# A change to a kernel

A Trainium2 kernel in Tile. Each change is traced through the code before it is run; then its result is given, and at the end why.

## The inputs

From the reference program:

~~~python
kernel_name = 'mk_seq_preln_d2_jaxref_r4_0e266a'
~~~

The reference program's inputs, by name, type and shape:

~~~text
L0_attn_x: float32 [1, 4096, 256]
L0_attn_Wk: float32 [64, 256]
L0_attn_Wv: float32 [64, 256]
L0_attn_Wq: float32 [64, 256]
L0_attn_fast_alpha: float32 []
L0_attn_slow_alpha: float32 []
L0_attn_nm_w1: float32 [128, 64]
L0_attn_nm_b1: float32 [128]
L0_attn_nm_w2: float32 [64, 128]
L0_attn_nm_b2: float32 [64]
L0_attn_ir_w1: float32 [64, 256]
L0_attn_ir_b1: float32 [64]
L0_attn_ir_w2: float32 [1, 64]
L0_attn_ir_b2: float32 [1]
L0_attn_pw: float32 [3, 256]
L0_attn_Wo: float32 [256, 64]
L0_attn_norm_w: float32 [64]
L0_ffn_w_router: float32 [256, 8]
L0_ffn_w1: float32 [8, 256, 1024]
L0_ffn_b1: float32 [8, 1024]
L0_ffn_w2: float32 [8, 1024, 256]
L0_ffn_b2: float32 [8, 256]
L1_attn_time_decay: float32 [256]
L1_attn_time_first: float32 [256]
L1_attn_W_tm: float32 [256, 768]
L1_attn_g1: float32 [256]
L1_attn_b1: float32 [256]
L1_attn_tmk: float32 [1, 1, 256]
L1_attn_tmv: float32 [1, 1, 256]
L1_attn_tmr: float32 [1, 1, 256]
L1_attn_W_cm: float32 [256, 1024]
L1_attn_W_cp: float32 [1024, 256]
L1_attn_g2: float32 [256]
L1_attn_b2: float32 [256]
L1_attn_cmk: float32 [1, 1, 256]
L1_attn_cmr: float32 [1, 1, 256]
L1_ffn_w1_w: float32 [1024, 256]
L1_ffn_w1_s: float32 [1024]
L1_ffn_w2_w: float32 [1024, 256]
L1_ffn_w2_s: float32 [1024]
L1_ffn_h1_w: float32 [1024, 1024]
L1_ffn_h1_s: float32 [1024]
L1_ffn_h2_w: float32 [1024, 1024]
L1_ffn_h2_s: float32 [1024]
L1_ffn_w3_w: float32 [256, 1024]
L1_ffn_w3_s: float32 [256]
~~~

## The kernel

This version passes the check below. Parts that the changes do not touch are left out, as marked.

~~~python
from contextlib import ExitStack
import concourse.bass as bass
import concourse.tile as tile
from concourse import mybir
from concourse.masks import make_identity
from concourse._compat import with_exitstack
F32 = mybir.dt.float32
I32 = mybir.dt.int32
F32R = mybir.dt.float32r
AF = mybir.ActivationFunctionType
ALU = mybir.AluOpType
AX = mybir.AxisListType
P = 128
S = 4096
D = 256
# ... lines 16 to 30 left out
for _name, _w in [
    ("alpha", 2), ("ir_b1", 1), ("ir_b2", 1), ("nm_b1", 1), ("nm_b2", 1), ("norm_w", 1),
    ("b1e", NE * FF // P), ("wd", 2), ("wu", 2), ("g1", 2), ("b1", 2), ("g2", 2), ("b2", 2),
    ("tm", 6), ("cmk", 2), ("cmr", 2), ("s1", 8), ("s2", 8), ("sh1", 8), ("sh2", 8), ("s3", D),
# ... lines 35 to 39 left out
def mk_seq_kernel(ctx: ExitStack, tc: tile.TileContext, a: dict, out: bass.AP):
# ... lines 41 to 69 left out
        o, _ = _COLS[name]
        return vec[:rows, o + i : o + i + 1]
    def cols(name):
        o, w = _COLS[name]
        return vec[:, o : o + w]
# ... lines 75 to 84 left out
    for o, nm in ((0, "WkT"), (DS, "WqT"), (2 * DS, "WvT"), (3 * DS, "pwT")):
# ... lines 86 to 90 left out
    for o, nm in ((0, "WvT"), (DS, "ir_w1T")):
# ... lines 92 to 95 left out
    o, _ = _COLS["ir_b1"]
# ... lines 97 to 112 left out
    def bcast(ap, shape):
        return ap.to_broadcast(shape)
    class Plan:
        def __init__(self, steps=()):
            self.steps = list(steps)
        def at(self, time, rank, step):
            self.steps.append((time, rank, len(self.steps), step))
        def run(self):
            for _, _, _, step in sorted(self.steps, key=lambda s: s[:3]):
                step()
    MIX, OUT, FEED, REST = range(4)
# ... lines 124 to 150 left out
    NF = FF // P
    a1 = ctx_a.enter_context(tc.tile_pool(name="a1", bufs=1))
    a2 = ctx_a.enter_context(tc.tile_pool(name="a2", bufs=2))
    al = cols("alpha")
# ... lines 155 to 164 left out
    with tc.tile_pool(name="pow", bufs=1) as tmp:
# ... lines 166 to 170 left out
        first = tmp.tile([P, P + 1], F32, name="first")
        nc.gpsimd.memset(first, 0.0)
        nc.gpsimd.memset(first[:, 0:1], 1.0)
        for f in range(2):
# ... lines 175 to 187 left out
            nc.vector.tensor_tensor_scan(pw, ab, first, 0.0, ALU.mult, ALU.add)
# ... lines 189 to 195 left out
    before = ac.tile([P, NE, NE], F32, name="before")
# ... lines 197 to 221 left out
    for r in range(2 * NE * S // (8 * P)):
        d, r = (xe_d, ys_d)[r * 8 * P // (NE * S)], r % (NE * S // (8 * P))
        nc.sync.dma_start(
            out=d[r * 8 * P : (r + 1) * 8 * P, :].rearrange("(p r) d -> p r d", r=8),
            in_=bcast(zero.unsqueeze(1), [P, 8, D]),
# ... lines 227 to 258 left out
        base=0, channel_multiplier=-1,
# ... lines 260 to 270 left out
    memory = {"ns": None, "n": 0}
    def moments(b, z, key, i):
# ... lines 273 to 277 left out
    def root(out, x, scale, eps):
        nc.vector.tensor_scalar(out, x, scale, eps, ALU.mult, ALU.add)
# ... lines 280 to 292 left out
    def project(b):
        z = zs[b]
        y = {}
        def mom(i):
            moments(b, y, "ln0", i)
        def roots():
            y["rs"] = a2.tile([P, NT], F32, tag="ln0_rs", name=f"ln0_rs_{b}")
            root(y["rs"], y["mv"][:, :, 1], 1.0, LN_EPS)
        def norm(i):
# ... lines 302 to 304 left out
        def flip(c):
            flipped(y, c, f"xnT_{b}")
        def keep(c):
# ... lines 308 to 359 left out
        def gates():
# ... lines 361 to 364 left out
            nc.vector.tensor_tensor(kd, us, bcast(ndec.unsqueeze(1), [P, NT, 2]), ALU.mult)
# ... lines 366 to 375 left out
        def keys():
            kq = z["KQ"] = KQ[b % 2]
            nc.vector.tensor_tensor(
                kq[:, :, 0, :], y["kq"][:, :, 0, :], bcast(y["rn"][:, :, 0:1], [P, NT, DS]),
                ALU.mult,
            )
        def queries():
            nc.vector.tensor_tensor(
                z["KQ"][:, :, 2:, :], bcast(y["kq"][:, :, 1:2, :], [P, NT, 2, DS]),
                bcast(y["rn"][:, :, 1:2].unsqueeze(3), [P, NT, 2, DS]), ALU.mult,
            )
        def ends():
            z["ke"] = a2.tile([P, NT, 2, DS], F32, tag="ke", name=f"ke_{b}", bufs=3)
            nc.vector.tensor_tensor(
                z["ke"], bcast(z["KQ"][:, :, 0:1, :], [P, NT, 2, DS]),
                bcast(kend.unsqueeze(1).unsqueeze(3), [P, NT, 2, DS]), ALU.mult,
            )
        def starts():
            ly = z["LY"] = a2.tile([P, NT, 2, 2, P], F32, tag="LY0", name=f"LY0_{b}")
            nc.vector.tensor_tensor(
                ly[:, :, :, 1, :DS], bcast(z["KQ"][:, :, 0:1, :], [P, NT, 2, DS]),
                bcast(y["kd"].unsqueeze(3), [P, NT, 2, DS]), ALU.mult,
            )
        def values():
            nc.vector.tensor_tensor(
                z["LY"][:, :, :, 1, DS:], bcast(z["v"].unsqueeze(2), [P, NT, 2, DS]),
                bcast(z["us"].unsqueeze(3), [P, NT, 2, DS]), ALU.mult,
            )
        def logits():
# ... lines 405 to 408 left out
            nc.vector.tensor_tensor(z["pr"], lg, bcast(mx.unsqueeze(2), [P, NT, 3]), ALU.subtract)
        def exps():
            nc.scalar.activation(z["pr"], z["pr"], AF.Exp)
        def shares():
# ... lines 413 to 416 left out
            nc.vector.tensor_tensor(pr, pr, bcast(sm.unsqueeze(2), [P, NT, 3]), ALU.mult)
            z["cr"] = a2.tile([P, NT, 2], F32, tag="cr", name=f"cr_{b}", bufs=4)
            nc.vector.tensor_tensor(
                z["cr"], pr[:, :, 0:2], bcast(al.unsqueeze(1), [P, NT, 2]), ALU.mult
            )
        def overlaps():
# ... lines 423 to 427 left out
            nc.vector.tensor_tensor(
                cw, z["pr"][:, :, 0:2], bcast(oma.unsqueeze(1), [P, NT, 2]), ALU.mult
            )
            nc.vector.tensor_tensor(cw, cw, bcast(qd.unsqueeze(2), [P, NT, 2]), ALU.mult)
        for t, rank, fn in (
            *((-42 + i / 2, REST, lambda i=i: mom(i)) for i in range(NT)), (-40.5, REST, roots),
            *((-38 + i / 2, REST, lambda i=i: norm(i)) for i in range(NT)),
            (-34, MIX, lambda: flip(0)), (-33.5, REST, lambda: keep(0)),
            (-33, MIX, lambda: flip(1)), (-32.5, REST, lambda: keep(1)),
            (-31, MIX, lambda: tokens_(0)), (-30.5, REST, lambda: keep_tokens(0)),
            (-30, MIX, lambda: tokens_(1)), (-29.5, REST, lambda: keep_tokens(1)),
            (-29, MIX, features), (-29, REST, squares), (-28.5, REST, keep_values),
            (-28, REST, gelus), (-27.25, REST, keep_gate),
            (-27.5, REST, norms), (-27, REST, logits), (-25, REST, keys), (-24, REST, queries),
            (-26, MIX, target1), (-25.5, REST, keep_target1), (-25, MIX, importance),
            (-24.5, REST, gates), (-24, MIX, target2), (-23.5, REST, keep_target2),
# ... lines 444 to 446 left out
        ):
            plan.at(4 * PACE * b + t, rank, fn)
    def factors(b, i):
# ... lines 450 to 452 left out
        def flip():
# ... lines 454 to 459 left out
        def keep():
# ... lines 461 to 471 left out
        def lower():
# ... lines 473 to 478 left out
            nc.vector.tensor_tensor(y["G"], bcast(y["pg"][:, 1:2, :], [P, 2, P]), cmask, ALU.mult)
# ... lines 480 to 559 left out
        for t, rank, fn in (
            (-13, MIX, flip), (-12.75, OUT, keep), (-12.5, OUT, decayed), (-9, MIX, gram),
            (-8.75, OUT, lower), (-6, MIX, lambda: turn(0)), (-5.75, OUT, lambda: keep_turn(0)),
            (26, MIX, flip_d), (26.25, OUT, keep_d), (31, MIX, write), (31.25, OUT, keep_write),
            (33, MIX, carry), (33.25, OUT, keep_carry), (34, MIX, read),
        ):
            plan.at(PACE * (NT * b + i) + t, rank, fn)
        for j in range(7):
            t = PACE * (NT * b + i) + 4 * j
            for f in range(2):
                plan.at(t + f / 2, FEED, lambda j=j, f=f: factor(j, f))
            plan.at(t + 1, OUT, lambda j=j: keep_factor(j))
            if j < 5:
                plan.at(t + 2.5, MIX, lambda j=j: turn(j + 1))
                plan.at(t + 2.75, OUT, lambda j=j: keep_turn(j + 1))
    def finish(b):
# ... lines 576 to 583 left out
        def scaled():
            y["o2"] = a1.tile([P, NT, 2, DS], F32, tag="o2", name=f"o2_{b}")
            nc.vector.tensor_tensor(
                y["o2"], z["pP"], bcast(z["cr"].unsqueeze(3), [P, NT, 2, DS]), ALU.mult
# ... lines 588 to 594 left out
        def spread():
            y["ub"] = a1.tile([P, NT, DS], F32, tag="ub", name=f"ub_{b}")
            nc.scalar.copy(y["ub"], bcast(y["er"].unsqueeze(2), [P, NT, DS]))
# ... lines 598 to 601 left out
        def updates():
            y["d0"] = a1.tile([DS, TB], F32, tag="d0", name=f"d0_{b}")
            nc.scalar.activation(y["d0"], y["pu"], AF.Identity, scale=-0.1, bias=one[:DS])
            y["d1"] = a1.tile([DS, TB], F32, tag="d1", name=f"d1_{b}")
            nc.vector.scalar_tensor_tensor(y["d1"], y["pu"], 0.1, z["nuT"], ALU.mult, ALU.mult)
        def neural():
            ns = z["ns"] = a2.tile([DS, TB], F32, tag="ns", name=f"ns_{b}")
            last = memory["ns"]
            nc.vector.tensor_tensor_scan(
                ns, y["d0"], y["d1"], 0.0 if last is None else last[:, TB - 1 : TB],
# ... lines 612 to 614 left out
        def reads():
            w2 = a1.tile([P, NT, 2, DS], F32, tag="w2", name=f"w2_{b}")
            nc.vector.tensor_tensor(
                w2, z["W"], bcast(z["cw"].unsqueeze(3), [P, NT, 2, DS]), ALU.mult
# ... lines 619 to 630 left out
        def add_neural():
            on = y["on"] = a1.tile([P, NT, DS], F32, tag="on", name=f"on_{b}")
            nc.vector.tensor_tensor(
                on, y["pn"], bcast(z["pr"][:, :, 2:3], [P, NT, DS]), ALU.mult
# ... lines 635 to 642 left out
        def norm_o():
            nc.vector.tensor_tensor(
                y["o"], y["o"], bcast(y["rm"].unsqueeze(2), [P, NT, DS]), ALU.mult
            )
        def flip_o():
            y["po"] = psb([DS, TB], f"po_{b}")
            for i in range(NT):
                nc.tensor.transpose(y["po"][:, i * P : (i + 1) * P], y["o"][:, i, :], ident)
        def keep_o():
            y["oT"] = a1.tile([DS, TB], F32, tag="oT", name=f"oT_{b}")
            nc.scalar.activation(
                y["oT"], y["po"], AF.Identity, scale=col("norm_w", rows=DS)
# ... lines 655 to 666 left out
        for t, rank, fn in (
            (56, REST, errors), (56.5, REST, offsets), (57, REST, squares), (57.5, REST, scaled),
            (59.5, REST, surprise), (61.5, REST, spread), (60.5, REST, reads), (61.5, REST, reads2),
            (63, MIX, flip_u), (63.5, REST, updates),
            (65, REST, neural), (68, MIX, flip_n), (68.5, REST, add_neural), (70, REST, squares_o),
            (71, REST, roots_o), (73, REST, norm_o), (75, MIX, flip_o), (75.5, REST, keep_o),
            (77, MIX, lambda: out_(0)), (77.5, REST, lambda: add_out(0)),
            (78, MIX, lambda: out_(1)), (78.5, REST, lambda: add_out(1)),
        ):
            plan.at(4 * PACE * b + t, rank, fn)
    def route(b):
# ... lines 678 to 680 left out
        def mom(i):
            moments(b, y, "ln1", i)
# ... lines 683 to 686 left out
        def roots():
            y["rs"] = a2.tile([P, NT], F32, tag="ln1_rs", name=f"ln1_rs_{b}")
            root(y["rs"], y["mv"][:, :, 1], 1.0, LN_EPS)
        def norm(i):
# ... lines 691 to 693 left out
        def flip(c):
            flipped(y, c, f"xr_{b}")
        def keep(c):
# ... lines 697 to 707 left out
        def below():
# ... lines 709 to 711 left out
            nc.vector.tensor_tensor(
                y["pr"], y["pl"], bcast(mx.unsqueeze(2), [P, NT, NE]), ALU.subtract
# ... lines 714 to 716 left out
        def probs():
# ... lines 718 to 721 left out
            nc.vector.tensor_tensor(pr, pr, bcast(sm.unsqueeze(2), [P, NT, NE]), ALU.mult)
            y["pj"], y["pi"] = bcast(pr.unsqueeze(2), sh), bcast(pr.unsqueeze(3), sh)
        def equal():
            y["eq"] = a1.tile(sh, F32, tag="eq", name=f"eq_{b}")
            nc.vector.tensor_tensor(y["eq"], y["pj"], y["pi"], ALU.is_equal)
            nc.vector.tensor_tensor(y["eq"], y["eq"], bcast(before.unsqueeze(1), sh), ALU.mult)
# ... lines 728 to 745 left out
        def places():
# ... lines 747 to 752 left out
            nc.vector.tensor_tensor(
                sp, sel[:, :, bs, :], bcast(pos.unsqueeze(1), [P, 2, NT, NE]), ALU.mult
# ... lines 755 to 773 left out
            after = a2.tile([P, 2 * NT], F32, tag="after", name=f"after_{b}")
# ... lines 775 to 782 left out
        def entries():
            sn = [P, NSLOT, 2 * NT]
            y["en"] = a1.tile(sn, F32, tag="en", name=f"en_{b}")
            nc.vector.tensor_tensor(
                y["en"], bcast(y["nr"].unsqueeze(1), sn), bcast(sid.unsqueeze(2), sn), ALU.is_equal
            )
            nc.vector.tensor_tensor(
                y["en"], y["en"],
                bcast(y["sf"].rearrange("p q i -> p (q i)").unsqueeze(1), sn), ALU.mult,
# ... lines 792 to 806 left out
        def gates():
            sg = a2.tile([P, 2, NT, NE], F32, tag="sp", name=f"sg_{b}")
            nc.vector.tensor_tensor(
                sg, sel[:, :, bs, :], bcast(y["pr"].unsqueeze(1), [P, 2, NT, NE]), ALU.mult
            )
            nc.vector.tensor_reduce(gate[:, :, bs], sg, AX.X, ALU.add)
        for t, rank, fn in (
            *((i / 2, REST, lambda i=i: mom(i)) for i in range(NT)), (1.5, REST, roots),
            *((3.5 + i / 2, REST, lambda i=i: norm(i)) for i in range(NT)),
            (6, MIX, lambda: flip(0)), (6.5, REST, lambda: keep(0)),
            (7, MIX, lambda: flip(1)), (7.5, REST, lambda: keep(1)),
            (9, MIX, logits), (9.5, REST, below), (12, REST, exps), (14, REST, probs),
            (15, REST, equal), (16, REST, ranks), (17, REST, chosen), (19, MIX, counts),
            (19.5, REST, places), (20.5, REST, lambda: sends(0)), (21.5, REST, lambda: sends(1)),
            (20.5, REST, firsts), (22, MIX, count_firsts), (22.5, REST, numbers), (23.5, REST, entries),
            (24.5, REST, table), (25, REST, gates),
        ):
            plan.at(4 * PACE * b + (ROUTE if b < NB - 1 else LAST) + t, rank, fn)
    def full_slots():
        y = {}
        def pick():
            sh, n = [P, NFULL, NE * NFULL], NE * NFULL
            full = a1.tile([P, NE, NFULL], F32, tag="full", name="full")
            nc.vector.tensor_tensor(full, bcast(run.unsqueeze(2), [P, NE, NFULL]), offs, ALU.subtract)
            nc.vector.tensor_scalar(full, full, float(SL), None, ALU.is_ge)
            full = full.rearrange("p e j -> p (e j)")
            rank = a1.tile([P, n], F32, tag="frank", name="frank")
            nc.vector.tensor_tensor_scan(rank, ones[:, :n], full, 0.0, ALU.mult, ALU.add)
            nc.vector.tensor_tensor(rank, rank, full, ALU.mult)
            at = a1.tile(sh, F32, tag="fat", name="fat")
            nc.vector.tensor_tensor(
                at, bcast(rank.unsqueeze(1), sh), bcast(sid[:, 1 : NFULL + 1].unsqueeze(2), sh),
                ALU.is_equal,
            )
            nc.vector.tensor_tensor(
                at, at, bcast(offs.rearrange("p e j -> p (e j)").unsqueeze(1), sh), ALU.mult
# ... lines 843 to 847 left out
            nc.vector.tensor_tensor(
                ge, bcast(y["off"][0:1].unsqueeze(2), [1, NFULL, NE]),
                bcast(ebase[0:1].unsqueeze(1), [1, NFULL, NE]), ALU.is_ge,
# ... lines 851 to 878 left out
        for t, rank, fn in (
            (25.2, REST, pick), (25.3, MIX, turn), (26, REST, marks), (26.5, MIX, before_),
            (27, REST, without),
        ):
            plan.at(4 * PACE * FULL + ROUTE + t, rank, fn)
    def gelu(out, x, bias):
        nc.scalar.activation(out, x, AF.Gelu_apprx_tanh, bias=bias)
    def full_slot(k, ups, downs):
        z = {}
        def tokens():
            z["e"] = nc.values_load(expk[0:1, k : k + 1], engines=[on.SP], min_val=0, max_val=NE - 1)
            z["row"] = nc.values_load(
                offk[0:1, k : k + 1], engines=[on.SP], min_val=0, max_val=NE * S - SL
            )
            if k < 2:
                if k == 0:
                    early["xg"] = a1.tile([P, NT, D], F32, tag="xn", name="xg_f")
                z["xg"] = early["xg"][:, NS2 * k : NS2 * (k + 1), :]
            else:
                z["xg"] = a1.tile([P, NS2, D], F32, tag=("vh", "hn")[k - 2], name=f"xg_f{k}")
            nc.sync.dma_start(
                out=z["xg"], in_=xe_d[bass.ds(z["row"], SL), :].rearrange("(i p) d -> p i d", p=P)
            )
        def fetch():
            z["w1"] = a2.tile([P, 2, FF], F32, tag="LY0", name=f"w1_f{k}")
            nc.sync.dma_start(
                out=z["w1"], in_=a["w1"][bass.ds(z["e"], 1)].rearrange("e (c p) h -> p (e c) h", p=P)
            )
            z["b1"] = me.tile([P, NF], F32, tag="b1", name=f"b1_f{k}", bufs=2)
            nc.sync.dma_start(out=z["b1"], in_=a["vecs"][:, bass.ds(z["e"] * NF + OB1, NF)])
            z["b2"] = me.tile([P, D], F32, tag="b2", name=f"b2_f{k}", bufs=2)
            nc.sync.dma_start(
                out=z["b2"], in_=a["b2"][bass.ds(z["e"], 1), :].to_broadcast([P, D])
            )
# ... lines 913 to 918 left out
        def flip():
# ... lines 920 to 925 left out
        def keep():
# ... lines 927 to 951 left out
        def store():
# ... lines 953 to 955 left out
        plan.at(FULL_AT, REST, tokens)
        if k == 0:
            plan.at(FULL_AT + 0.1, REST, fetch)
            plan.at(FULL_AT + 0.2, REST, fetch2)
        plan.at(ups[0] - 2, MIX, flip)
        plan.at(ups[0] - 1.5, OUT, keep)
        du, dd = (ups[1] - ups[0]) / NF, (downs[1] - downs[0]) / NF
        for h in range(NF):
            plan.at(ups[0] + du * h, FEED, lambda h=h: up(h))
            plan.at(ups[0] + du * (h + 1), OUT, lambda h=h: keep_up(h))
        for i in range(NS2):
            for q in range(NF // 2):
                plan.at(downs[0] + dd * (4 * i + q), FEED, lambda i=i, q=q: down(i, q))
            plan.at(downs[0] + dd * (4 * i + 4), OUT, lambda i=i: add(i))
        plan.at(downs[1] + 0.1, REST, store)
        return fetch, fetch2
    def table_end():
# ... lines 973 to 976 left out
        po = psb([1, NREST], "po_t")
        nc.tensor.matmul(po, ones[:, 0:1], slots[:, :NREST], start=True, stop=True)
        off = a1.tile([1, NREST], F32, tag="toff", name="off")
        nc.vector.tensor_copy(off, po)
# ... lines 981 to 983 left out
        nc.vector.tensor_tensor(
            ge, bcast(off.unsqueeze(2), sn), bcast(ebase[0:1].unsqueeze(1), sn), ALU.is_ge
# ... lines 986 to 993 left out
    NREST = NSLOT - NFULL
# ... lines 995 to 997 left out
    at = (
        ((END - 25, END - 17), (END - 17, END - 5)), ((END - 5, END + 3), (END + 3, END + 12.5)),
        ((END + 13, END + 21), (END + 21, END + 29)), ((END + 29, END + 37), (END + 37, END + 45)),
    )
# ... lines 1002 to 1020 left out
    FFW = (
        ("w1r", "w1T", 2, FF), ("w2r", "w2T", 2, FF), ("h1r", "h1T", NF, FF), ("h2r", "h2T", NF, FF),
        ("w3r", "w3T", NF, D),
    )
    CH = 1024
    flag = moe_c.tile([P, 1], F32, name="flag")
    flagi = moe_c.tile([1, 1], I32, name="flagi")
    FFP = [(nm, src, j, CH // n, n) for nm, src, k, n in FFW for j in range(0, k, CH // n)]
    odd = mt.tile([P, len(FFP)], F32, name="odd", bufs=1)
    def ff_check(plan, time, q):
        nm, src, j, kc, n = FFP[q]
        z = {}
        def load():
            z["t"] = mt.tile([P, kc, n], F32, tag="fft", name=f"fft_{q}", bufs=1)
            nc.sync.dma_start(
                out=z["t"], in_=a[src][j * P : (j + kc) * P, :].rearrange("(c p) n -> p c n", p=P)
            )
        def differences():
            r = mt.tile([P, kc, n], F32R, tag="ffr", name=f"ffr_{q}", bufs=1)
            nc.vector.tensor_copy(r, z["t"])
            nc.vector.tensor_tensor(z["t"], z["t"], r.bitcast(F32), ALU.not_equal)
            nc.vector.tensor_reduce(
                odd[:, q : q + 1], z["t"].rearrange("p c n -> p (c n)"), AX.X, ALU.max
            )
        for k, step in ((0, load), (9.5, differences)):
            plan.at(time + k, REST, step)
    def ff_flag():
        nc.vector.tensor_reduce(flag, odd, AX.X, ALU.max)
        pfl = psc([1, P], "pfl")
        nc.tensor.transpose(pfl, flag, ident)
        nc.vector.tensor_reduce(flag[0:1, :], pfl, AX.X, ALU.max)
        nc.vector.tensor_copy(flagi, flag[0:1, :])
    w_tm = rw.tile([P, 2, 3 * D], F32, name="w_tm")
# ... lines 1054 to 1060 stand in the diff
        turn, t = t // TURN, t % TURN
        for (t0, at0), (t1, at1) in zip(AMONG, AMONG[1:]):
            if t0 <= t < t1:
                return 13 * SLOT + 3 * SLOT * turn + at0 + (at1 - at0) * (t - t0) / (t1 - t0)
    def experts(slots, last):
        plan = Plan()
        s0 = slots[0]
        def slot(s):
            z = {}
            def fetch():
                e = nc.values_load(expi[0:1, s : s + 1], engines=[on.SP], min_val=0, max_val=NE - 1)
                z["row"] = nc.values_load(
                    offi[0:1, s : s + 1], engines=[on.Pool], min_val=0, max_val=NE * S - SL
                )
                z["xg"] = mt.tile([P, NS2, D], F32, tag="xg", name=f"xg_{s}", bufs=3)
                nc.gpsimd.dma_start(
                    out=z["xg"],
                    in_=xe_d[bass.ds(z["row"], SL), :].rearrange("(i p) d -> p i d", p=P),
                )
                z["w1"] = mw.tile([P, 2, FF], F32, tag="w1", name=f"w1_{s}")
                nc.sync.dma_start(
                    out=z["w1"], in_=a["w1"][bass.ds(e, 1)].rearrange("e (c p) h -> p (e c) h", p=P)
                )
                z["b1"] = mw.tile([P, NF], F32, tag="b1", name=f"b1_{s}", bufs=3)
                nc.sync.dma_start(out=z["b1"], in_=a["vecs"][:, bass.ds(e * NF + OB1, NF)])
                z["e"] = e
                z["b2"] = mw.tile([P, D], F32, tag="b2", name=f"b2_{s}", bufs=3)
                nc.sync.dma_start(out=z["b2"], in_=a["b2"][bass.ds(e, 1), :].to_broadcast([P, D]))
            def fetch2():
                z["w2"] = mw.tile([P, NF, D], F32, tag="w2", name=f"w2_{s}")
                nc.sync.dma_start(
                    out=z["w2"],
                    in_=a["w2"][bass.ds(z["e"], 1)].rearrange("e (c p) n -> p (e c) n", p=P),
                )
            def flip():
# ... lines 1096 to 1102 left out
            def keep():
# ... lines 1104 to 1128 left out
            def store():
# ... lines 1130 to 1133 left out
            plan.at(base - SLOT - NF + 0.5 if s > s0 + 1 else s - s0 - 20, REST, fetch)
            plan.at(base - 0.1 if s > s0 + 1 else s - s0 - 20, REST, fetch2)
            plan.at(base - NF + 0.5, MIX, flip)
            plan.at(base - NF + 1, OUT, keep)
            for h in range(NF):
                plan.at(base + h, FEED, lambda h=h: up(h))
                plan.at(base + h + 1, OUT, lambda h=h: keep_up(h))
            base += SLOT + (NF if s < last else 0)
            for i in range(NS2):
                for k in range(NF // 2):
                    plan.at(base + 4 * i + k, FEED, lambda i=i, k=k: down(i, k))
                plan.at(base + 4 * i + 4, OUT, lambda i=i: add(i))
            plan.at(base + NF, REST, store)
# ... lines 1147 to 1151 left out
        for k, (w, nm) in enumerate(((w_tm, "W_tm"), (w_cm, "W_cm"), (w_cp, "W_cp"))):
# ... lines 1153 to 1155 left out
                    out=w, in_=a[nm].rearrange("(c p) n -> p c n", p=P)
                ),
            )
        for q in range(len(FFP)):
            ff_check(plan, 12 * q, q)
        plan.at(12 * len(FFP) + 4, REST, ff_flag)
        return plan
    def other_slots(s):
        if s < NREST:
            with tc.If(n_slots > s):
                with tc.manual_schedule():
                    experts([s], s).run()
                other_slots(s + 1)
    TC = 256
    NC = S // TC
    NI = TC // P
    mhalf = moe_c.tile([P, 2, NI], F32, name="mhalf")
    nc.gpsimd.memset(mhalf, -0.5)
    def root_of(rs, var):
        nc.vector.tensor_scalar(rs, var, LN_EPS, None, ALU.add)
        nc.gpsimd.tensor_tensor(rs, rs, mhalf[:, 0, :], ALU.pow)
    def half_tanh(x):
        nc.scalar.activation(x, x, AF.Tanh, scale=0.5)
    def tokens(d, n):
        return d[n * TC : (n + 1) * TC, :].rearrange("(i p) d -> p i d", p=P)
    TURN = 22
    WHEN = dict(
        load=2, gathers=(-2, -1, 0, 1), combine=12, moments=13, roots=13, norm_a=14, norm_i=14,
        flip_a=16, keep_a=16, flip_i=17, keep_i=17, project=(19, 26, 34), share=(18, 25, 33),
        mix=(20, 27, 35),
        maxima=26, steps=27, decays=28, sums=29, logs=30, differences=31, sides=32, weights=34,
        gates=37, values=36, state=37, total=38, invert=(41, 42, 43, 43), divide=44, gated=45,
# ... lines 1188 to 1194 stand in the diff
        c1 = own.enter_context(tc.tile_pool(name="c1", bufs=1))
        c2 = own.enter_context(tc.tile_pool(name="c2", bufs=2))
        at = plan.at
        omt = cc.tile([P, 6], F32, name="omt")
        nc.vector.tensor_scalar(omt, cols("tm"), -1.0, 1.0, ALU.mult, ALU.add)
        omk = cc.tile([P, 2], F32, name="omk")
        nc.vector.tensor_scalar(omk, cols("cmk"), -1.0, 1.0, ALU.mult, ALU.add)
        omr = cc.tile([P, 2], F32, name="omr")
        nc.vector.tensor_scalar(omr, cols("cmr"), -1.0, 1.0, ALU.mult, ALU.add)
        carry = {}
        for nm, start in (("m", NEG_INF), ("s", 0.0), ("bb", NEG_INF), ("aa", 0.0)):
            carry[nm] = cc.tile([P, 2, 1], F32, name=f"carry_{nm}")
            nc.gpsimd.memset(carry[nm], start)
        zs = [{} for _ in range(NC)]
        def stats(srcs, nm, part):
            n = len(srcs)
            sb = c2.tile([P, n, 6], F32, tag=f"st_{part}", name=f"{nm}_st")
            mv = c2.tile([P, n, 2], F32, tag=f"mv_{part}", name=f"{nm}_mv")
            for i, x in enumerate(srcs):
                nc.vector.bn_stats(out=sb[:, i, :], in_=x)
                nc.vector.bn_aggr(out=mv[:, i, :], in_=sb[:, i, :])
            return mv
        def normed(srcs, mv, rs, nm):
            y = c2.tile([P, NI, D], F32, tag="tok", name=nm)
            for i, x in enumerate(srcs):
                nc.vector.tensor_scalar(
                    y[:, i, :], x, mv[:, i, 0:1], rs[:, i : i + 1], ALU.subtract, ALU.mult
                )
            return y
        def flipped(src, nm):
            pt = psb([P, 2, TC], nm)
            for c in range(2):
                for i in range(NI):
# ... lines 1228 to 1231 left out
        def fetch(n):
            z = zs[n]
            def load():
                if n == 0:
                    z["x"] = cc.tile([P, NI, D], F32, name="xt_0")
                else:
                    z["x"] = c2.tile([P, NI, D], F32, tag="x", name=f"xt_{n}", bufs=5)
                nc.sync.dma_start(out=z["x"], in_=tokens(x1_d, n))
            def gather(q, i):
                if q == 0 and i == 0:
                    z["yg"] = c1.tile([P, 2, NI, D], F32, tag="yg", name=f"yg_{n}")
                t = n * NI + i
                nc.gpsimd.indirect_dma_start(
                    out=z["yg"][:, q, i, :], out_offset=None, in_=ys_d,
                    in_offset=bass.IndirectOffsetOnAxis(ap=placei[:, q, t : t + 1], axis=0),
                )
            base = TURN * n
            at(base + WHEN["load"], REST, load)
            for q in range(2):
                for i in range(NI):
                    at(base + WHEN["gathers"][2 * q + i], REST, lambda q=q, i=i: gather(q, i))
        def time_mix(n):
            z = zs[n]
            base = TURN * n
            def combine():
                x = z["xs"] = [z["x"][:, i, :] for i in range(NI)]
                for q in range(2):
                    for i in range(NI):
                        t = n * NI + i
# ... lines 1261 to 1264 left out
            def moments():
                z["mv"] = stats(z["xs"], f"ln2_{n}", "t")
            def roots():
                rs = z["rs"] = c2.tile([P, 2, NI], F32, tag="rs_t", name=f"rs_t_{n}")
# ... lines 1269 to 1288 left out
            def keep_i():
                xiT = z["xiT"] = c2.tile([P, 2, TC], F32, tag="fT", name=f"xiT_{n}")
                for c in range(2):
                    nc.scalar.activation(
                        xiT[:, c, :], z["pi"][:, c, :], AF.Identity, scale=col("g1", c),
                        bias=col("b1", c),
                    )
            def share(j):
                z["xm", j] = c2.tile([P, 2, TC], F32, tag="xm", name=f"xm_{n}_{j}", bufs=1)
                for h in range(2):
                    nc.scalar.activation(
                        z["xm", j][:, h, :], z["xaT"][:, h, :TC], AF.Identity,
                        scale=omt[:, 2 * j + h : 2 * j + h + 1],
# ... lines 1302 to 1318 left out
            for rank, step in (
                (REST, combine), (REST, moments), (REST, roots), (REST, norm_a), (MIX, flip_a),
                (REST, keep_a), (REST, norm_i), (MIX, flip_i), (REST, keep_i),
            ):
                at(base + WHEN[step.__name__], rank, step)
            for j in range(3):
                at(base + WHEN["project"][j], MIX, lambda j=j: project(j))
                at(base + WHEN["share"][j], REST, lambda j=j: share(j))
                at(base + WHEN["mix"][j], REST, lambda j=j: mix(j))
        def wkv(n):
# ... lines 1329 to 1337 left out
            def keep(nm, y):
                nc.vector.tensor_copy(carry[nm], y[:, :, -1:])
            def maxima():
                m = with_last("wm", "m")
                for h in range(2):
                    nc.vector.tensor_tensor_scan(
                        m[:, h, 1:], bcast(col("wd", h), [P, TC]), z["kvr", 0][:, h, :],
                        carry["m"][:, h, :], ALU.add, ALU.max,
                    )
                keep("m", m)
# ... lines 1348 to 1360 left out
            def sums():
# ... lines 1362 to 1367 left out
                keep("s", s_)
            def logs():
                nc.scalar.activation(z["eb"], z["s"], AF.Ln, bias=eps8)
            def differences():
                bb = with_last("wa", "bb")
                nc.vector.tensor_tensor(bb[:, :, 1:], z["m"][:, :, 1:], z["eb"], ALU.add)
                keep("bb", bb)
# ... lines 1375 to 1389 left out
            def weights():
                nc.scalar.activation(z["e1"], z["e1"], AF.Exp)
                nc.scalar.activation(z["d"], z["d"], AF.Exp, scale=-1.0)
# ... lines 1393 to 1402 left out
            def state():
# ... lines 1404 to 1409 left out
                keep("aa", aa)
# ... lines 1411 to 1431 left out
            for rank, step in (
                (REST, maxima), (REST, steps), (REST, decays), (REST, sums), (MIX, logs),
                (REST, differences), (REST, sides), (REST, weights), (REST, gates), (REST, values),
                (REST, state), (REST, total), (REST, divide), (REST, gated), (REST, result),
            ):
                at(base + WHEN[step.__name__], rank, step)
            for q in range(4):
                at(base + WHEN["invert"][q], REST, lambda q=q: invert(q))
        def channel_mix(n, turn):
            z = zs[n]
            base = TURN * turn
            def flip_back():
                if n == 0:
                    nc.scalar.copy(z["x2T"][:, :, 0:1], zs[NC - 1]["x2T"][:, :, TC : TC + 1])
                z["px"] = psc([P, NI, D], f"px2_{n}")
                for i in range(NI):
# ... lines 1448 to 1452 left out
            def moments():
                z["mv"] = stats([z["px"][:, i, :] for i in range(NI)], f"ln4_{n}", "c")
            def roots():
                z["rs"] = c2.tile([P, NI], F32, tag="rs_c", name=f"rs_c_{n}")
                root_of(z["rs"], z["mv"][:, :, 1])
            def norm():
                z["xn"] = normed(
                    [z["px"][:, i, :] for i in range(NI)], z["mv"], z["rs"], f"xc_{n}"
                )
            def flip():
                z["pc"] = flipped(z["xn"], f"xcT_{n}")
            def keep():
                xnT = z["xnT"] = c2.tile([P, 2, TC], F32, tag="fT", name=f"xcT_{n}")
                for c in range(2):
                    nc.scalar.activation(
                        xnT[:, c, :], z["pc"][:, c, :], AF.Identity, scale=col("g2", c),
                        bias=col("b2", c),
                    )
            def shares():
                z["xk"] = c1.tile([P, 2, TC], F32, tag="xk", name=f"xk_{n}")
                z["rr"] = c1.tile([P, 2, TC], F32, tag="rr", name=f"rr_{n}")
                for t, w in ((z["rr"], omr), (z["xk"], omk)):
                    for c in range(2):
                        nc.scalar.activation(
                            t[:, c, :], z["x2T"][:, c, :TC], AF.Identity, scale=w[:, c : c + 1]
# ... lines 1478 to 1488 left out
            def mix(g, h):
                nc.vector.scalar_tensor_tensor(
                    z["k2"][:, g, h], z["pk", g, h], col("cmk", h),
                    bcast(z["xk"][:, h : h + 1, :], [P, 2, TC]), ALU.mult, ALU.add,
# ... lines 1493 to 1522 left out
            def flip_out():
                z["py"] = psb([P, NI, D], f"py_{n}")
                for i in range(NI):
# ... lines 1526 to 1532 left out
            for rank, name, step in (
                (MIX, "flip_back", flip_back), (REST, "moments_c", moments), (REST, "roots_c", roots),
                (REST, "norm_c", norm), (MIX, "flip_c", flip), (REST, "keep_c", keep),
                (REST, "shares", shares), (REST, "share_r", share_r), (OUT, "gate_r", gate_r),
                (REST, "gated_c", gated), (REST, "total_c", total), (MIX, "flip_out", flip_out),
                (REST, "result_c", result),
            ):
                at(base + WHEN[name], rank, step)
            for (g, h), t in zip(((0, 0), (0, 1), (1, 0), (1, 1)), WHEN["up"]):
                at(base + t, MIX, lambda g=g, h=h: up(g, h))
                for q, step in ((1, mix), (2, relu), (2, square)):
                    at(base + t + q, REST, lambda step=step, g=g, h=h: step(g, h))
            for (c, half), t in zip(((0, 0), (0, 1), (1, 0), (1, 1)), WHEN["down"]):
                at(base + t, MIX, lambda c=c, half=half: down(c, half))
        chunks = []
        for n in range(NC):
            fetch(n)
# ... lines 1550 to 1552 left out
            chunks.append((n, lambda z=zs[n]: z["x"], TURN * (n or NC) + WHEN["done"]))
        return chunks
    def ff_split(own, plan):
        d2 = own.enter_context(tc.tile_pool(name="d2", bufs=2))
        at = plan.at
        TP = 2 * TC
        banks = [0]
        def psf(shape, name):
            banks[0] += 1
            if banks[0] % 4:
                return psa(shape, name)
            return ps.tile(shape, F32, tag="p", name=name, bufs=1)
        def halves(tag, shape, nm, bufs=None):
            return [
                d2.tile(shape, F32R, tag=f"{tag}{u}", name=f"{nm}_{u}", bufs=bufs) for u in ("hi", "lo")
# ... lines 1568 to 1573 left out
        def pair(p, two, base):
            z = {"part": {}}
            def moments(g):
                n, x, _ = two[g]
                st = d2.tile([P, NI, 6], F32, tag="st", name=f"ln5_st_{n}", bufs=1)
                mv = z["mv"] = d2.tile([P, NI, 2], F32, tag="mv", name=f"ln5_mv_{n}", bufs=1)
                for i in range(NI):
                    nc.vector.bn_stats(out=st[:, i, :], in_=x()[:, i, :])
                    nc.vector.bn_aggr(out=mv[:, i, :], in_=st[:, i, :])
            def roots(g):
                z["rs"] = d2.tile([P, NI], F32, tag="rs", name=f"ln5_rs_{two[g][0]}", bufs=1)
                root_of(z["rs"], z["mv"][:, :, 1])
            def norm(g):
                n, x, _ = two[g]
                z["xn"] = d2.tile([P, NI, D], F32, tag="xn", name=f"xf_{n}", bufs=1)
                for i in range(NI):
# ... lines 1590 to 1593 left out
            def flip(g):
                z["pt"] = psf([P, 2, TC], f"xfT_{two[g][0]}")
                for c in range(2):
                    for i in range(NI):
# ... lines 1598 to 1601 left out
            def keep(g):
                if g == 0:
                    z["x"] = halves("x", [P, 2, TP], f"xf_p{p}", 1)
                hi, lo = (x[:, :, g * TC : (g + 1) * TC] for x in z["x"])
                nc.scalar.copy(hi, z["pt"])
                nc.vector.tensor_tensor(lo, z["pt"], hi.bitcast(F32), ALU.subtract)
            def fetch(q):
                w = d2.tile([P, FF], F32R, tag="part", name=f"part_{p}_{q}", bufs=4)
                if q < 4:
                    v = w.rearrange("p (i c n) -> p i c n", i=2, c=2)
                    cut = slice(2 * q * P, 2 * (q + 1) * P)
                    srcs = [(v[:, i], a[nm][:, cut]) for i, nm in enumerate(("w1T", "w2T"))]
                else:
                    if q < 4 + 2 * NF:
                        nm, j = ("h1T", "h2T")[(q - 4) // NF], (q - 4) % NF
                        src = a[nm][:, j * P : (j + 1) * P]
                    else:
                        j = q - 4 - 2 * NF
                        src = a["w3T"][j * FF // 2 : (j + 1) * FF // 2, :]
                    v = w.rearrange("p (c n) -> p c n", n=src.shape[1])
                    srcs = [(v, src)]
                z["part"][q] = v
                for o, src in srcs:
                    nc.gpsimd.dma_start(out=o, in_=src.rearrange("(c p) n -> p c n", p=P))
            def first(j):
                for i in range(2):
                    z["h0", j, i] = psf([P, TP], f"pf{i}_{p}_{j}")
                    for c in range(2):
                        product(
                            z["h0", j, i], z["part"][j // 2][:, i, c, (j % 2) * P : (j % 2 + 1) * P],
                            z["x"], c, 2,
                        )
            def layer(l, src, j, half):
                nm = ("sh1", "sh2")[l]
                if half == 0:
                    z[nm, j] = psf([P, TP], f"p{nm}_{p}_{j}")
                for k in range(half * NF // 2, (half + 1) * NF // 2):
                    product(z[nm, j], z["part"][4 + NF * l + j][:, k, :], z[src], k, NF)
            def last(i):
                if i % 2 == 0:
                    z["po"] = psf([P, NI, D], f"pf3_{p}_{i}")
                for k in range(NF):
                    for u in range(2):
                        nc.tensor.matmul(
                            z["po"][:, i % 2, :], z["sh2"][u][:, k, i * P : (i + 1) * P],
                            z["part"][4 + 2 * NF + k // 4][:, k % 4, :],
                            start=(k == 0 and u == 0), stop=(k == NF - 1 and u == 1),
                        )
# ... lines 1650 to 1656 stand in the diff
                    nc.vector.scalar_tensor_tensor(
                        h, z["h0", j, 1], col("s2", j), sl, ALU.mult, ALU.mult
# ... lines 1659 to 1664 stand in the diff
            def again(g):
                n = two[g][0]
                z["xo", g] = d2.tile([P, NI, D], F32, tag="xo", name=f"xo_{n}")
                nc.sync.dma_start(out=z["xo", g], in_=tokens(x2_d, n))
            def scale(g):
                z["ot"] = d2.tile([P, NI, D], F32, tag="ot", name=f"ot_{two[g][0]}")
                nc.vector.tensor_tensor(
                    z["ot"], z["po"], bcast(cols("s3").unsqueeze(1), [P, NI, D]), ALU.mult
                )
            def store(g):
                nc.vector.tensor_tensor(z["ot"], z["ot"], z["xo", g], ALU.add)
# ... lines 1676 to 1692 stand in the diff
                            t + 2 * j + half, FEED,
# ... lines 1694 to 1703 stand in the diff
        d2 = own.enter_context(tc.tile_pool(name="d2", bufs=2))
        def part(nm, k, j, n, q):
            t = d2.tile([P, k, n], F32, tag="w", name=f"{nm}_{q}_{j}", bufs=3)
            nc.sync.dma_start(
                out=t, in_=a[nm][:, j * n : (j + 1) * n].rearrange("(c p) n -> p c n", p=P)
            )
            return t
        w3s = load_rows(d1, "w3s", a["w3T"])
        for b in range(NB):
            xb = d1.tile([P, NT, D], F32, tag="x", name=f"xb_{b}")
            nc.sync.dma_start(
                out=xb, in_=x2_d[b * TB : (b + 1) * TB, :].rearrange("(i p) d -> p i d", p=P)
            )
            xn = d1.tile([P, NT, D], F32, tag="xn", name=f"xg_{b}")
            layernorm(d2, [xb[:, i, :] for i in range(NT)], xn, f"ln6_{b}")
            xnT = d1.tile([P, 2, TB], F32, tag="xnT", name=f"xgT_{b}")
            to_features(xn, NT, lambda c, pt: nc.vector.tensor_copy(xnT[:, c, :], pt), f"xgT_{b}")
            cur = d2.tile([P, NF, TB], F32, tag="h", name=f"g0_{b}")
            for j in range(NF):
                p1 = psa([P, TB], f"pg1_{b}_{j}")
                p2 = psb([P, TB], f"pg2_{b}_{j}")
                for pp, nm in ((p1, "w1T"), (p2, "w2T")):
                    w = part(nm, 2, j, P, b)
                    for c in range(2):
                        nc.tensor.matmul(pp, w[:, c, :], xnT[:, c, :], start=(c == 0), stop=(c == 1))
                sl = d2.tile([P, TB], F32, tag="sl", name=f"gl_{b}_{j}")
                nc.scalar.activation(sl, p1, AF.Silu, scale=col("s1", j))
                nc.vector.scalar_tensor_tensor(cur[:, j, :], p2, col("s2", j), sl, ALU.mult, ALU.mult)
            for nm, src in (("sh1", "h1T"), ("sh2", "h2T")):
                nxt = d2.tile([P, NF, TB], F32, tag="h", name=f"g{nm}_{b}")
                for j in range(NF):
                    w = part(src, NF, j, P, b)
# ... lines 1736 to 1740 left out
                    nc.scalar.activation(nxt[:, j, :], pp, AF.Gelu, scale=col(nm, j))
                cur = nxt
            ot = d1.tile([P, NT, D], F32, tag="ot", name=f"og_{b}")
            for i in range(NT):
# ... lines 1745 to 1750 left out
                nc.vector.tensor_tensor(ot[:, i, :], pp, cols("s3"), ALU.mult)
                nc.gpsimd.tensor_tensor(ot[:, i, :], ot[:, i, :], xb[:, i, :], ALU.add)
            nc.sync.dma_start(
                out=out[b * TB : (b + 1) * TB, :].rearrange("(i p) d -> p i d", p=P), in_=ot
# ... lines 1755 to 1758 left out
    later = [s for s in front.steps if s[0] >= CUT]
    both = first_slots()
    for t, rank, _, step in front.steps[: len(front.steps) - len(later)]:
        both.at(among(t), rank, step)
# ... lines 1763 to 1767 left out
    with ExitStack() as own:
# ... lines 1769 to 1771 left out
        for n, x, time in chunks:
            plan.at(time, REST, lambda n=n, x=x: nc.sync.dma_start(out=tokens(x2_d, n), in_=x()))
        for p in range(NC // 2):
            two = chunks[2 * p : 2 * p + 2]
            pair(p, two, two[1][2])
# ... lines 1777 to 1783 left out
def kernel(**inputs):
# ... lines 1785 to 1797 left out
    parts = {
# ... lines 1799 to 1816 left out
        "sh1": chunks(g[M1 + "h1_s"]),
        "sh2": chunks(g[M1 + "h2_s"]),
        "s3": spread(g[M1 + "w3_s"]),
# ... lines 1820 to 1859 left out
~~~

## The check

Each version is built for the chip and then run in the instruction-level simulator with its race detector on. The run must end, and the outputs must be finite and agree with the reference within bounds. A version can fail by a data race, a semaphore race, a deadlock, NaN or inf, wrong values, a read of memory that it has not written, or a refusal by the build. The simulator fills memory that was never written with NaN and refuses most reads of bytes that still belong to an earlier tile. Tile gives a tile its slot at its first write; tiles of one tag take their slots in the order in which the code first writes them, while other ready work may be reordered; a deadlock over slots is found when the kernel is built.

## Change 1, to the kernel above

~~~diff
--- before.py
+++ after.py
@@ -1054,7 +1054,7 @@
     w_cm = rw.tile([P, 2, FF], F32, name="w_cm")
     w_cp = rw.tile([P, NF, D], F32, name="w_cp")
     SLOT = 2 * NF
-    CUT = 126
+    CUT = 120
     NSURE = 2 * S // SL + 3 - NFULL
     AMONG = ((0, 0.0), (6, 8.3), (7, 9.5), (8, 12.5), (12, 24.5), (22, 3.0 * SLOT))
     def among(t):
@@ -1188,7 +1188,7 @@
         result=46,
         flip_back=48, moments_c=50, roots_c=50, norm_c=51.5, shares=53, flip_c=54, keep_c=54,
         up=(57, 58, 60, 61), share_r=60, gate_r=61, down=(66, 67, 68, 69), gated_c=69, total_c=71,
-        flip_out=73, result_c=74, done=81,
+        flip_out=73, result_c=74, done=75,
     )
     def mixing(own, plan):
         cc = own.enter_context(tc.tile_pool(name="cc", bufs=1))
@@ -1650,7 +1650,7 @@
             def act(nm, j):
                 if j == 0:
                     z[nm] = halves("h", [P, NF, TP], f"{nm}_{p}")
-                h = d2.tile([P, TP], F32, tag="hf", name=f"hf_{nm}_{p}_{j}")
+                h = z[nm, "h", j] = d2.tile([P, TP], F32, tag="hf", name=f"hf_{nm}_{p}_{j}", bufs=3)
                 if nm == "h0":
                     sl = d2.tile([P, TP], F32, tag="sl", name=f"sl_{p}_{j}")
                     nc.scalar.activation(sl, z["h0", j, 0], AF.Silu, scale=col("s1", j))
@@ -1659,6 +1659,8 @@
                     )
                 else:
                     nc.scalar.activation(h, z[nm, j], AF.Gelu, scale=col(nm, j))
+            def split(nm, j):
+                h = z[nm, "h", j]
                 hi, lo = z[nm]
                 nc.scalar.copy(hi[:, j, :], h)
                 nc.vector.tensor_tensor(lo[:, j, :], h, hi[:, j, :].bitcast(F32), ALU.subtract)
@@ -1676,17 +1678,18 @@
                 nc.sync.dma_start(out=tokens(out, two[g][0]), in_=z["ot"])
             for g in range(2):
                 for t, rank, step in (
-                    (1, REST, moments), (1, REST, roots), (2, REST, norm), (5, MIX, flip),
-                    (5, REST, keep),
+                    (1, REST, moments), (1, REST, roots), (2, REST, norm), (4.5, MIX, flip),
+                    (4.5, REST, keep),
                 ):
                     at(two[g][2] + t, rank, lambda step=step, g=g: step(g))
-                for t, rank, step in ((45, REST, again), (49, OUT, scale), (50, REST, store)):
+                for t, rank, step in ((44, REST, again), (48, OUT, scale), (49, REST, store)):
                     at(base + t + 2 * g, rank, lambda step=step, g=g: step(g))
             for j in range(NF):
-                at(base + 7 + j, FEED, lambda j=j: first(j))
-                at(base + 8 + j, OUT, lambda j=j: act("h0", j))
+                at(base + 6 + j, FEED, lambda j=j: first(j))
+                at(base + 7 + j, OUT, lambda j=j: act("h0", j))
+                at(base + 7 + j + (1.2 if j < NF - 1 else 0.1), OUT, lambda j=j: split("h0", j))
             for l, src in ((0, "h0"), (1, "sh1")):
-                t = base + 15 + 2 * NF * l
+                t = base + 14 + 2 * NF * l
                 for j in range(NF):
                     for half in range(2):
                         at(
@@ -1694,10 +1697,11 @@
                             lambda l=l, src=src, j=j, half=half: layer(l, src, j, half),
                         )
                     at(t + 2 * j + 2, OUT, lambda l=l, j=j: act(("sh1", "sh2")[l], j))
+                    at(t + 2 * j + 2.1, OUT, lambda l=l, j=j: split(("sh1", "sh2")[l], j))
             for i in range(2 * NI):
-                at(base + 47 + i, FEED, lambda i=i: last(i))
+                at(base + 46 + i, FEED, lambda i=i: last(i))
             for q in range(4 + 2 * NF + 2):
-                at(base + 2 * q + (2.6 if q == 2 else 1.3), MIX, lambda q=q: fetch(q))
+                at(base + 2 * q + (1.6 if q == 2 else 0.3), MIX, lambda q=q: fetch(q))
         return pair
     def ff_whole(own):
         d1 = own.enter_context(tc.tile_pool(name="d1", bufs=1))
~~~

### Trace

**Step 1. The diff, hunk by hunk.**
- `CUT = 126` to `120`: moves front steps timed 120 to 126 out of `both` and into `later`.
- `done=81` to `75`: moves the store to `x2_d` and every pair's `base` six units earlier.
- `act`: tag `hf` goes to `bufs=3`, and the tile is kept under `z[nm, "h", j]`.
- New `split(nm, j)`: takes over the writes of `hi[:, j, :]` and `lo[:, j, :]` (tags `hhi`, `hlo`).
- Times: `flip`/`keep` 4.5, `again` 44, `scale` 48, `store` 49, `first` 6+j, `act("h0")` 7+j, new `split("h0")`, layers from 14.
- New `split` for `sh1` and `sh2` at `t + 2 * j + 2.1`.
- `last` at 46+i; `fetch` at 2q+0.3, with q=2 at 5.6.

**Step 2. Constants.** `part` covers `w1T` in four cuts of 2·128 columns, and `last` uses `part[... + k // 4]` with two parts, so FF=1024 and NF=8. `TP = 512`, `NI = 2`. `Plan.run` sorts by `s[:3]`, that is time, rank, then insertion; ranks are MIX 0, OUT 1, FEED 2, REST 3. Time decides before rank.

**Step 3. CUT.** The bodies at lines 1755 to 1767 are partly left out. `later` is chosen by `s[0] >= CUT`, and `both` takes the first `len(front.steps) - len(later)` steps, which assumes sorted steps; the sort is not printed. Nothing in the printed lines lets this be settled, so no finding is drawn here.

**Step 4. done=75.** `result_c` is at TURN·turn+74, REST. The store `tokens(x2_d, n), in_=x()` is at +75 and `moments` at +76. Does the lambda `z["x"]` still see the finished chunk? `result_c` at 74 precedes 75, so the store is traced after it. Tag `x` with `bufs=5`: chunk n is loaded at 22n+2 and last read by `norm` at 22n+77, so about four are live at once, and five at the cut, since chunks 1 to 5 are loaded before `CUT` and read by `norm` after it. No slot is asked for too soon.

**Step 5. x halves.** `keep(1)` at base+4.5 writes the second half of `z["x"]`; `first(0)` is at base+6. The next pair's `keep(0)` is at base+44−22+4.5 = base+26.5, and this pair's last reader of `x` is `first(7)` at base+13. With one buffer that order holds.

**Step 6. Fetches, tag `part`, four slots.**
- First trips: q=0 at 0.3, q=1 at 2.3, q=2 at 5.6, q=3 at 6.3. Readers `first(0)` at 6, `first(2)` at 8, `first(4)` at 10, `first(6)` at 12, each later than its fetch.
- Middle: q=4 at 8.3 takes the slot of q=0, whose last reader `first(1)` is at 7. q=8 at 16.3 takes that of q=4, whose layer halves are at 14 and 15.
- Last: q=20 at 40.3 follows q=16, read at 38 and 39. q=21 at 42.3 follows q=17, read at 40 and 41.
- Next pair: q=2 at 44+5.6 = 49.6 takes the slot of q=20, last read by `last(3)` at 49.

Every reader of an old tile is written before the reuse, so there is no slot cycle.

**Step 7. `hf` with three buffers.** `act("h0", j)` is at 7+j and `split` at 8.2+j, so act(1) at 8 comes before split(0) at 8.2, and act(2) at 9 comes after it. Two are live. For j=7: act at 14, split(7) at 14.1, split(6) at 14.2. Both names are set by then: `z["h0", "h", 7]` at 14 and `z["h0", "h", 6]` at 13. The key `("h0", "h", j)` does not collide with `z["h0", j, i]`. The growth is one [P, 512] fp32 tile, 2 KiB per partition; the total of all open pools cannot be formed from the printed lines.

**Step 8. Are the h0 pieces written before layer 0 reads them?** `layer(0, "h0", 0, 0)` at base+14 FEED reads k 0 to 3; split(3) is at 11.2. `half` 1 at base+15 reads k 4 to 7; the latest split is 14.2. Closed by those times.

**Step 9. The sh1 pieces and layer 1.** For l=0, t=base+14, so split("sh1", j) is at base+16.1+2j: j=0 at 16.1, j=3 at 22.1, j=7 at 30.1. Layer 1 begins at t=base+14+16=base+30. Half 0 at 30 reads `range(0, 4)`, complete by 22.1. Half 1 at 31 reads k 4 to 7, complete by 30.1. The 0.1 delay is harmless here because the first half-layer skips k=7.

**Step 10. The sh2 pieces and `last`.** For l=1, t=base+30. `act("sh2", j)` is at base+32+2j and split at base+32.1+2j: j=0 at 32.1, j=3 at 38.1, j=7 at act 46, split 46.1. The reader is `at(base + 46 + i, FEED, lambda i=i: last(i))`, so `last(0)` is at base+46. Does `last(0)` avoid k=7? It runs `for k in range(NF)` and `for u in range(2)`, reading `z["sh2"][u][:, k, i * P : (i + 1) * P]` for every k from 0 to 7. At time base+46 the order is act("sh2", 7) (OUT), then `last(0)` (FEED). Then, at 46.1, split("sh2", 7) writes `hi[:, 7, :]` and `lo[:, 7, :]`.

So the two matmuls of k=7 in `last(0)` are written before the only writer of those bytes. Formerly `act` itself wrote `hi` and `lo`, at OUT of the same time as `last(0)`, so rank put the writer first. The split out of `act`, 0.1 later, removed that.

Could dependency tracking restore the order? Tile takes dependencies from the order of the accesses as traced: the later write becomes a write-after-read against the matmul and must wait for it. Reordering of ready work cannot bring the write forward.

**Step 11. What those bytes hold.** `halves("h", ...)` leaves `bufs` at None, so the pool's two apply. The order is h0, sh1, sh2, so the first pair's sh2 takes the slot of h0, whose last reader is layer 0 at base+29; sh2's first write is at 32.1. Column k=7 of the sh2 tile has never been written as sh2 when `last(0)` reads it, and its bytes are still those of h0's k=7. The simulator refuses such a read. `last(1)` at 47 comes after 46.1 and is sound; the fault recurs at `last(0)` of every pair.

**Step 12. The remaining places.** `scale(0)` at 48 OUT follows `last(1)` at 47. `scale(1)` at 50 OUT follows `last(3)` at 49. `again` at 44 and 46 precedes `store` at 49 and 51. `psf` allocations keep their relative order apart from the shifted flips; the bank count of `psa` is not printed.

**Step 13. Weighing.** The schedule of slots closes, but the read in step 10 is out of order on every schedule of the `ff_split` path. The call of `ff_split` is left out, but the printed `pair` calls stand under no `tc.If`, so that path is likely always taken. The expected first failure is a read of bytes of `sh2` that still belong to the earlier h0 tile, refused in the simulator. NaN or wrong values would be the less likely label for the same fault.

Verdict before the run: it reads memory that it has not written, or goes out of bounds (chance of passing: 4 in 100).

### Result

The version read memory that it had not written, or went out of bounds.

~~~text
RuntimeError: Attempt to read data for sbuf tensor sh2_0_hi_11302 (id: 1738) accessed memory that's potentially conflicting with
  - h0_0_hi_10685 (line 1567, id: 1655)
~~~

## Trying a fix

Steps 10 and 11 found this fault. The tensor of the message, `sh2_0_hi_11302` (id 1738), is the first pair's `sh2` upper half; `h0_0_hi_10685` (id 1655, line 1567) is the earlier `h` tile in its slot. The `2.1` must become 2 for its last column.

~~~diff
--- before.py
+++ after.py
@@ -1698,5 +1698,8 @@
                         )
                     at(t + 2 * j + 2, OUT, lambda l=l, j=j: act(("sh1", "sh2")[l], j))
-                    at(t + 2 * j + 2.1, OUT, lambda l=l, j=j: split(("sh1", "sh2")[l], j))
+                    at(
+                        t + 2 * j + (2 if l == 1 and j == NF - 1 else 2.1), OUT,
+                        lambda l=l, j=j: split(("sh1", "sh2")[l], j),
+                    )
             for i in range(2 * NI):
                 at(base + 46 + i, FEED, lambda i=i: last(i))
~~~

At base+46 the order becomes `act("sh2", 7)`, `split("sh2", 7)` by insertion, then `last(0)` by rank, so all eight columns are written first. The other splits keep their delay, and `sh1` column 7 at 30.1 still precedes its reader at 31. No tile, buffer or byte is added, and the build already passed. What remains is a second fault hidden behind this read, likeliest in the left-out handling of `CUT`. Chance of passing: 90 in 100.

The patched version passed the check.

The pass confirms that placing the last `sh2` split before `last(0)` cures the fault; the patched version was not run on a chip. It gives up only that split's 0.1 delay. "must become 2" is too strong: reading column 7 later would also do. "upper half" is wrong for `hi`: it is the F32R copy of `h`, and `lo` is the remainder. The forecast's worry about `CUT` was a guess at left-out lines. The code shows no other place to mend.

## Why change 1 failed

`Plan.run` sorts by time before rank, and that order is what Tile traces. In the passing kernel `act` wrote hi and lo itself, with rank OUT at the same time as `last(0)`, so rank put the write first. A chip would be harmed too (not run): the later write waits for the read, so the matmul would sum h0's column 7.

The trace in hindsight. Step 10 decided it, and step 11 named the right earlier owner. The result also settles step 13's doubt whether the `ff_split` path is checked, since the message names its tiles. Steps 3 (`CUT`), 7 (the total of all open pools) and 12 (the banks of `psa`) rested on left-out lines. The patched version leaves `CUT = 120` and the three `hf` buffers as they were, and it passed, which settles them for this check.

To carry over. When a producer step in a time-sorted plan is split and its second half gets a small delay, compare each trip's new time with the first reader of its piece; here only the last `sh2` trip comes too late. A rank decides only when the times are equal.
